# A change to a kernel

A Trainium2 kernel in raw Bass. Each change is traced through the code before it is run; then its result is given, and at the end why.

## The inputs

From the reference program:

~~~python
kernel_name = 'mk_recurrent_d1_jaxref_r4_7fabcd'
_drawn_inputs = setup_inputs
def setup_inputs(seed: int=0):
    np.random.seed(seed)
    _w = jnp.asarray
    def _L0_attn_setup():
        import jax, jax.numpy as jnp
        import numpy as np
        B, S, D = (4, 512, 256)
        SCALE = 1.0 / np.sqrt(D)
        key = jax.random.key(seed)
        k1, k2, k3 = jax.random.split(key, 3)
        x = jax.random.normal(k1, (B, S, D), dtype=jnp.float32)
        bound = 1.0 / np.sqrt(D)
        W_qk = jax.random.uniform(k2, (D, D), minval=-bound, maxval=bound, dtype=jnp.float32)
        W_v = jax.random.uniform(k3, (D, D), minval=-bound, maxval=bound, dtype=jnp.float32)
        alibi_slope = jnp.full((1,), 0.5, dtype=jnp.float32)
        return {'x': x, 'W_qk': W_qk, 'W_v': W_v, 'alibi_slope': alibi_slope}
    _L0_attn_in = _L0_attn_setup()
    def _L0_ffn_setup():
        import math
        import jax, jax.numpy as jnp
        import numpy as np
        B, S, D, F, E = (8, 512, 256, 1024, 8)
        CAPACITY_FACTOR = 1.0
        key = jax.random.key(seed)
        k1, k2, k3, k4 = jax.random.split(key, 4)
        x = jax.random.normal(k1, (B, S, D), dtype=jnp.float32)
        Wr = jax.random.normal(k2, (D, E), dtype=jnp.float32) * (1.0 / math.sqrt(D))
        W1 = jax.random.normal(k3, (E, D, F), dtype=jnp.float32) * (1.0 / math.sqrt(D))
        W2 = jax.random.normal(k4, (E, F, D), dtype=jnp.float32) * (1.0 / math.sqrt(F))
        return {'x': x, 'Wr': Wr, 'W1': W1, 'W2': W2}
    _L0_ffn_in = _L0_ffn_setup()
    _d = {'L0_attn_x': _L0_attn_in['x'], 'L0_attn_W_qk': _L0_attn_in['W_qk'], 'L0_attn_W_v': _L0_attn_in['W_v'], 'L0_attn_alibi_slope': _L0_attn_in['alibi_slope'], 'L0_ffn_Wr': _L0_ffn_in['Wr'], 'L0_ffn_W1': _L0_ffn_in['W1'], 'L0_ffn_W2': _L0_ffn_in['W2']}
    _x0 = _d['L0_attn_x']
    _d['L0_attn_x'] = jax.random.normal(jax.random.fold_in(jax.random.key(seed), 1), (2, 2048, 256), dtype=_x0.dtype)
    del _x0
    return _d
def setup_inputs(seed=0):
    import zlib
    import numpy as np
    out = dict(_drawn_inputs(seed))
    spreads = {}
    factors = {'L0_attn_W_qk': 3.262}
    for name, (base, spread) in spreads.items():
        noise = np.random.default_rng([zlib.crc32(name.encode()), seed]).standard_normal(out[name].shape)
        drawn = base * np.exp(spread * noise) if base else spread * noise
        out[name] = jnp.asarray(drawn.astype(out[name].dtype))
    for name, factor in factors.items():
        out[name] = (out[name] * factor).astype(out[name].dtype)
    return out
~~~

## The kernel

This version passes the check below. Parts that the changes do not touch are left out, as marked.

~~~python
from contextlib import ExitStack
import concourse.bass as bass
from concourse import mybir
P = 128
B, S, D = 2, 2048, 256
E, F = 8, 1024
T = B * S
CAP = T // E
KD = D // P
NT = S // P
TILES = B * NT
GT = 4
GTOK = GT * P
NG = NT // GT
GROUPS = B * NG
NF = F // P
SJ = CAP // P
ROW = D + 8
PCOL, TCOL = 0, 1
NOWHERE = float(1 << 20)
PIECE = 512
WCOLS = KD * F
PIECES = WCOLS // PIECE
X_UP = 2.0 ** 2
ACC_DOWN = 2.0 ** -8 / X_UP
W_TOP = 14
E_TOP = 4
UNDO = 2.0 ** 8
SM_SCALE = 2.0 ** -4
P_UP = 2.0 ** 14
VCOLS = D + 2
EPS = 1e-5
HALVED = 6
PICK, SPLIT, QRY, VAL = -2, -1, 0, KD
RANK = HALVED
UNITS = HALVED + 1
LATE = GROUPS - 1
REST = TILES - GT
HB = 4
NX = 3
LEAD = 2
SPLIT_AT = {1: (0, 1), 2: (2,), 3: (3,), 4: (4,), 5: (5,), 6: (6, 7)}
MAX_AT = {2: (0, 1), 3: (2, 3), 4: (4, 5), 5: (6, 7)}
F32 = mybir.dt.float32
F16 = mybir.dt.float16
I32 = mybir.dt.int32
U32 = mybir.dt.uint32
ALU = mybir.AluOpType
ACT = mybir.ActivationFunctionType
AX = mybir.AxisListType
def chunks(t):
    return t % NT // GT + 1 if 0 <= t < TILES else 0
def chunk_no(t, c):
    return sum(chunks(k) for k in range(t)) + c
def chunk_blocks(t, c):
    return GT if c < chunks(t) - 1 else t % GT + 1
def key_slot(b, g):
    return g if g else b * NG
def coming(t):
    return chunks(t + 1) if t + 1 != REST else 0
def left(t):
    return chunks(t - 1) if t != REST else 0
def layer_kernel(nc, x, w_qk, w_v, slope, w_r, w_e, out, slots, rows, tops, gates):
    with ExitStack() as ctx:
        def sb(name, shape, dt=F32):
            return ctx.enter_context(nc.sbuf_tensor(name, shape, dt))
        def sem(name):
            return ctx.enter_context(nc.semaphore(name))
        ident = sb("ident", [P, P])
        before = sb("before", [P, P], F16)
# ... lines 71 to 107 left out
        rstd = [sb(f"rstd{k}", [P, GT]) for k in range(2)]
        xT = sb("xT", [P, NG + 1, GT, 2 * KD, P], F16)
        v_h = sb("v_h", [P, NG + 1, GT, VCOLS], F16)
        even = sb("even", [P, 4 * KD])
        v_l = sb("v_l", [P, NG + 1, GT, D], F16)
        qT_h = [sb(f"qT_h{k}", [P, KD, GTOK], F16) for k in range(2)]
        qT_l = [sb(f"qT_l{k}", [P, KD, GTOK], F16) for k in range(2)]
        logits = sb("logits", [P, 2, GT, E])
        lmax = sb("lmax", [P, GT])
# ... lines 117 to 120 left out
        kmax = sb("kmax", [P, GT])
        chosen = sb("chosen", [P, GT, E], F16)
        counts = sb("counts", [P, GT + 1, E])
        place = sb("place", [P, GT, E])
# ... lines 125 to 136 left out
        sc = sb("sc", [P, 2, S])
        cmin = sb("cmin", [P, 2, NG])
        rmin = sb("rmin", [P, 2])
        rinv = sb("rinv", [P, 2])
        pT = sb("pT", [P, 2, NT, 2, P], F16)
        wsmall = sc[:, 1, 0:3 * KD * D].rearrange("p (a k n) -> p a k n", a=3, k=KD)
        raw = sb("raw", [P, 2, WCOLS])
        wraw = [sc, raw]
        w_h = [sb(f"w_h{k}", [P, 2, WCOLS], F16) for k in range(2)]
        w_l = [sb(f"w_l{k}", [P, 2, WCOLS], F16) for k in range(2)]
        pmax = sb("pmax", [P, 2, PIECES])
        wmax = sb("wmax", [P, 2])
# ... lines 149 to 151 left out
        wexp = sb("wexp", [P, 2])
        wup = [sb(f"wup{k}", [P, 2]) for k in range(2)]
        wdn = sb("wdn", [P, 2])
        ymul = [sb(f"ymul{k}", [P, 1]) for k in range(2)]
        xeT = [sb(f"xeT{k}", [P, 2 * KD, CAP], F16) for k in range(2)]
        enote = [sb(f"enote{k}", [P, SJ, ROW - D]) for k in range(2)]
        pk = [sb(f"pk{k}", [P, SJ]) for k in range(2)]
        get_idx = [sb(f"get_idx{k}", [P, SJ], U32) for k in range(2)]
        put_idx = [sb(f"put_idx{k}", [P, SJ], U32) for k in range(2)]
        hid_h = sb("hid_h", [P, HB, CAP], F16)
        hid_l = sb("hid_l", [P, HB, CAP], F16)
        gate = sb("gate", [P, SJ, D])
        wall = gate.rearrange("p j d -> p (j d)")[:, 0:2 * P]
        back = [[backs[:, j, :] for j in range(SJ)],
                [xg[j // 2].rearrange("p g d -> p (g d)")[:, j % 2 * 2 * D:(j % 2 + 1) * 2 * D] for j in range(SJ)]]
        p_rows = [sb(f"p_rows{k}", [P, GT, 2, P], F16) for k in range(2)]
        warm = sb("warm", [P, 5])
        root = sb("root", [P, GT])
        seed = [sb(f"seed{k}", [P, GT]) for k in range(2)]
        seed_sq = sb("seed_sq", [P, GT])
        seed_sqv = sb("seed_sqv", [P, GT])
        bank = [ctx.enter_context(nc.psum_tensor(f"bank{k}", [P, 512], F32)) for k in range(8)]
        sc_ps, tr_ps, pv_ps, aux = bank[0:2], bank[2:4], bank[4:6], bank[6:8]
        small_turn, small_back = bank[1][0:3, 0:P], bank[6][:, 0:3]
        x_ps = pv_ps
        w_turn, w_back = aux[0][0:2, 0:P], aux[1][:, 0:2]
        y_ps = [[bank[2 + 2 * k + j // 2][:, j % 2 * D:(j % 2 + 1) * D] for j in range(SJ)] for k in range(2)]
        x_in = [sem(f"x_in{k}") for k in range(2)]
        small_in = sem("small_in")
        slope_in = sem("slope_in")
        slots_empty = sem("slots_empty")
# ... lines 183 to 226 left out
        hi_made = sem("hi_made")
        logits_made = sem("logits_made")
        bias_rest = sem("bias_rest")
        below_made = sem("below_made")
        lexp_made = sem("lexp_made")
        chosen_made = sem("chosen_made")
        prob_set = sem("prob_set")
        slot_made = sem("slot_made")
        score_full = sem("score_full")
        score_read = sem("score_read")
        least_made = sem("least_made")
        exp_made = sem("exp_made")
        turned = sem("turned")
        pT_hi = sem("pT_hi")
        pT_lo = sem("pT_lo")
        pT_in = [sem(f"pT_in{k}") for k in range(2)]
        pv_full = sem("pv_full")
        s_made = sem("s_made")
        w_maxed = sem("w_maxed")
        w_put = sem("w_put")
        w_spread = sem("w_spread")
        w_turned = sem("w_turned")
        w_repeated = sem("w_repeated")
        w_told = sem("w_told")
        w_scaled = sem("w_scaled")
        w_hi = sem("w_hi")
        w_lo = sem("w_lo")
        idx_made = sem("idx_made")
        h_full = sem("h_full")
        h_hi = sem("h_hi")
        h_lo = sem("h_lo")
# ... lines 258 to 270 left out
        gates_e = gates.rearrange("(e j p) d -> e p j d", p=P, j=SJ)
        last_s, last_g, last_in = so[LATE % 2], so[1 - LATE % 2], xn
        slots_e = slots.rearrange("(e j p) d -> e p j d", p=P, j=SJ)
        slots_r = slots[:, 0:D].bitcast(F16).rearrange("(e r) d -> e r d", r=CAP)
        w_k = w_e.rearrange("e k p n -> e p k n")
        block = ctx.enter_context(nc.Block())
        def score_bank(t, n):
            return aux[n % 2] if t == REST else sc_ps[n % 2]
        def least(t):
            return cmin[:, t % 2, 0:1] if chunks(t) == 1 else rmin[:, t % 2:t % 2 + 1]
        def steps(t):
            return range(max(coming(t), chunks(t), left(t)))
        def last_step(t, c):
            return c == len(steps(t)) - 1
        def by_dma(t, c):
            if t in (REST - 1, TILES - 1):
                return False
            if chunks(t) == 4:
                return c == 1 if t == NT - 1 else c in ((1, 2) if t < NT else (0, 1, 2))
            return chunks(t) == 3 and c < 2
        def turn_no(t, c):
            return sum(not by_dma(k, m) for k in range(t) for m in range(chunks(k))) + sum(not by_dma(t, m) for m in range(c))
        def dma_no(t, c):
            return chunk_no(t, c) - turn_no(t, c)
        def chunk_cols(t, c):
            return slice(c * GTOK, c * GTOK + chunk_blocks(t, c) * P)
        def turned_halves(t, c):
            at = pT[:, t % 2, c * GT:c * GT + chunk_blocks(t, c), :, :]
            return at[:, :, 0, :], at[:, :, 1, :]
        def row_halves(t, c):
            k = dma_no(t, c) % 2
            return p_rows[k][:, :, 0, :], p_rows[k][:, :, 1, :]
        def in_blocks(ap):
            return ap.rearrange("p (b t) -> p b t", t=P)
        def units_after(t, c):
            g, j = t // GT + 1, t % GT
            first, last = c == 0, last_step(t, c)
            early = {0: [(1, QRY), (1, QRY + 1)], 1: [(1, VAL), (1, VAL + 1), (0, PICK)],
                     2: [(1, VAL + 2), (1, VAL + 3)], 3: [(0, RANK)] * first, 4: [(1, PICK)] * last,
                     5: [(1, RANK)] * last, 6: [(2, QRY), (2, QRY + 1)] * first + [(2, VAL), (2, VAL + 1)] * last,
                     7: [(2, VAL + 2), (2, VAL + 3)] * last, 8: [(2, PICK)] * first + [(2, RANK)] * (c == 1),
                     NT + GT: [(NG + 1, RANK)] * first}.get(t, [])
            if g >= LATE or t < 2 * GT:
                mine = []
            elif j == 0:
                mine = [QRY, QRY + 1] * last
            elif j < GT - 1:
                mine = [VAL + 2 * j - 2, VAL + 2 * j - 1] * last
            else:
                mine = [PICK] * first + [RANK] * (last and g != NG + 1)
            later = [(n, SPLIT) for n in SPLIT_TILE if (t, c) == (SPLIT_TILE[n], 1 if chunks(t) == GT else len(steps(t)) - 1)]
            end = {REST - 8: [SPLIT] * first,
                   REST - 5: [VAL, VAL + 1] * last,
                   REST - 4: [VAL + 2, VAL + 3] * first + [PICK] * (c == 1),
                   REST - 3: [RANK] * first,
                   REST - 2: [QRY, QRY + 1] * last}.get(t, [])
            return early + [(g, n) for n in mine] + later + [(LATE, n) for n in end]
        SPLIT_TILE = {2: 3, 3: 6, 4: 10, 5: 13, 6: 15}
        STATS_TILE = {4: 3, 8: 4, 11: 5, 13: 6, 14: 7}
        FIRST_MAX, FIRST_SCALE, FIRST_SPLIT = (9, 9, 9, 9, 10, 10, 10, 11), 12, (13, 13, 13, 14, 15, 20, 21, 22)
        SECOND_MAX = (25, 25, 26, 26, 26, 27, 27, 27)
        SECOND_LOAD = 23
        FIRST_ROWS = REST - 2
        in_order = [(0, n) for n in range(RANK)]
        in_order += [(g, n) for t in range(REST) for c in steps(t) for g, n in units_after(t, c) if n >= QRY]
        in_halves = [(g, n) for g, n in in_order if n < RANK]
        def unit_no(g, n):
            return in_order.index((g, n))
        def half_no(g, n):
            return in_halves.index((g, n))
        def part(n, t, c):
            tight = len(steps(t)) - (3 if coming(t) > chunks(t) else 2)
            free = [s for s in steps(t) if s != tight]
            calm = [s for s in free if PICK not in [m for _, m in units_after(t, s)]] or free
            return [k for k in range(n) if calm[k * len(calm) // n] == c]
        def ahead_of_low(t, c):
            return 0 < c == chunks(t) < coming(t)
        def share(tiles, t, c):
            at = [q for q in range(2 * PIECES) if tiles[q] == t]
            return [at[k] for k in part(len(at), t, c)]
        def piece(q):
            return q // PIECES, slice(q % PIECES * PIECE, (q % PIECES + 1) * PIECE)
        def var_to(g):
            return 1 if g == 0 else g + 2
        def tile_rows(g, h):
            return xT[:, g, 2 * h:2 * h + 2, 0:KD, :], xT[:, g, 2 * h:2 * h + 2, KD:2 * KD, :]
        def turned_tiles(h):
            return x_ps[h][:, :].rearrange("p (j k t) -> p j k t", j=2, k=KD)
        def made_to(g):
            return g * GT + GT if g < 2 else GT + GT + g - 1
        def rows_to(g):
            return g - 1
        def turned_to(g):
            return ((g - 2) // NX + 1) * GT * 16
        def apart(eng):
            eng.sem_inc(passed, 1)
        @block.sync
        def _(sp):
# ... lines 369 to 372 left out
            def spread(e):
                sp.wait_ge(w_maxed, e + 1)
                sp.dma_start(tops[e, 0:2 * P].rearrange("(p m) -> p m", m=2), wmax[:, :]).then_inc(w_put, 16)
                sp.wait_ge(w_put, e * 16 + 16)
                sp.dma_start(wall[:, :], tops[e, 0:2 * P].partition_broadcast(P)).then_inc(w_spread, 16)
            def turn(g):
                at = key_slot(g // NG, g % NG)
                if g > NG:
                    sp.wait_ge(score_full, chunk_no(NT, 0))
                for j in range(GT):
                    sp.wait_ge(xn_lo, rows_to(g))
                    sp.dma_start_transpose(xT[:, at, j, :, :], halves[g % NX][:, j, :]).then_inc(xT_in[g % NX], 16)
            def rows_of(g):
                sp.wait_ge(xT_lo, 2 * g + 2)
                for j in range(GT):
                    sp.dma_start_transpose(halves[g][:, j, :].rearrange("p (b d) -> p b d", d=P),
                                           xT[:, g, j, :, :].rearrange("p b t -> p (b t)")).then_inc(rows_back[g], 16)
            def group_out(g):
                k, n = g % 2, (g // 2 + 1) * 16
                sp.wait_ge(x_in[k], n)
                sp.dma_start(out_g[g], xg[k][:, :, :]).then_inc(out_first[k], 16)
                sp.dma_start(rows_g[g][:, :, 0:D], xg[k][:, :, :]).then_inc(rows_x[k], 16)
            def group_in(g):
                k, n = g % 2, (g // 2 + 1) * 16
                sp.wait_ge(xn_made, made_to(g))
                sp.wait_ge(out_first[k], n)
                sp.wait_ge(rows_x[k], n)
                sp.dma_start(xg[k][:, :, :], x_g[g + 2]).then_inc(x_in[k], 16)
            def group_s(g):
                sp.wait_ge(s_made, g * GT + GT)
                sp.dma_start(rows_g[g][:, :, D:2 * D], so[g % 2][:, :, :]).then_inc(rows_s[g % 2], 16)
            def next_rows(e):
                k = e % 2
                if e >= 2:
                    sp.wait_ge(h_full, (e - 1) * NF)
                    sp.wait_ge(idx_made, e - 1)
                sp.dma_start(enote[k][:, :, :], slots_e[e][:, :, D:ROW]).then_inc(enote_in[k], 16)
                sp.dma_start_transpose(xeT[k][:, :, :], slots_r[e]).then_inc(xeT_in[k], 16)
            def chunk_turn(t, c):
                i = dma_no(t, c)
                sp.wait_ge(pT_lo, chunk_no(t, c) + 1)
                sp.wait_ge(pv_full, t - 1)
                sp.dma_start_transpose(pT[:, t % 2, c * GT:c * GT + GT, :, :].rearrange("p b h t -> p (b h) t"),
                                       p_rows[i % 2][:, :, :, :].rearrange("p b h t -> p (b h t)")
                                       ).then_inc(pT_in[i % 2], 16)
            def next_weights(e):
                k = e % 2
                sp.wait_ge(w_lo, (e - 1) * 2 * PIECES)
                sp.dma_start(wraw[k][:, :, :], w_k[e]).then_inc(w_in[k], 16)
            sp.wait_ge(small_in, 48)
            group_out(0)
            group_in(0)
            rows_of(0)
            for t in range(REST):
                g = t // GT
                if t % GT == 0 and g + 1 < LATE and g + 1 != NG + 1:
                    group_out(g + 1)
                if t % GT == 1:
                    if g + 1 <= NG:
                        group_in(g + 1)
                    if g:
                        group_s(g - 1)
                if t == 1:
                    rows_of(1)
                if t == 5:
                    sp.dma_start(raw[:, :, :], w_k[0]).then_inc(w_in[1], 16)
                if t == SPLIT_TILE[NG + 1]:
                    group_out(NG + 1)
                for c in steps(t):
                    if by_dma(t, c):
                        chunk_turn(t, c)
                if t == SPLIT_TILE[NG + 1]:
                    group_in(NG + 1)
                for n in (*SPLIT_TILE, LATE):
                    if t == {5: 14, LATE: REST - 8}.get(n, SPLIT_TILE.get(n)):
                        turn(n)
                if t == FIRST_SCALE - 1:
                    spread(0)
                if t == SECOND_LOAD:
                    sp.wait_ge(w_lo, 2 * PIECES)
                    sp.dma_start(raw[:, :, :], w_k[1]).then_inc(w_in[1], 16)
                if t == FIRST_ROWS:
                    for k in range(NX):
                        sp.wait_ge(slots_out[k], len(range(k, GROUPS, NX)) * GT * 16)
                    next_rows(0)
                    next_rows(1)
            spread(1)
            sp.wait_ge(turned, turn_no(REST, 0))
            sp.wait_ge(pT_lo, chunk_no(REST, 0))
            sp.dma_start(sc[:, :, :], w_k[2]).then_inc(w_in[0], 16)
            group_s(LATE - 1)
            def gates_out(e):
                sp.wait_ge(gate_made, (e + 1) * SJ + 2 * SJ)
                sp.dma_start(gates_e[e], gate[:, :, :]).then_inc(gates_put, 16)
            for e in range(E):
# ... lines 468 to 471 left out
                if e == E - 2:
                    sp.wait_ge(xn_lo, rows_to(LATE))
                    sp.dma_start(last_in[:, :, :], x_g[LATE]).then_inc(last_x, 16)
                gates_out(e)
            for t in range(REST, TILES):
                for c in steps(t):
                    if by_dma(t, c):
                        chunk_turn(t, c)
            for j in range(GT):
                if j < 2:
                    sp.wait_ge(mixed_pool, j + 1)
                else:
                    sp.wait_ge(mixed_dve, j - 1)
                sp.dma_start(out_g[LATE][:, j, :], last_s[:, j, :]).then_inc(out_last, 16)
            sp.wait_ge(out_last, GT * 16)
        @block.gpsimd
# ... lines 488 to 490 left out
            def step(ins):
                count[0] += 1
                ins.then_inc(pool_step, 1)
            def settle():
                pool.wait_ge(pool_step, count[0])
# ... lines 496 to 517 left out
            def refined(g, near):
                k = g % 2
                step(g_.tensor_tensor(sq[:, :], near[:, :], near[:, :], ALU.mult))
                settle()
                step(g_.tensor_tensor(sqv[:, :], sq[:, :], var[k][:, :], ALU.mult))
                settle()
                step(g_.tensor_scalar(newton[:, :], sqv[:, :], -0.5, 1.5, ALU.mult, ALU.add))
                settle()
                g_.tensor_tensor(rstd[k][:, :], newton[:, :], near[:, :], ALU.mult).then_inc(rstd_made, 1)
            def inverse(g):
                pool.wait_ge(var_made, var_to(g))
                pool.wait_ge(rstd_made, g)
                step(g_.tensor_tensor(rec[:, :], var[g % 2][:, :], power[:, :], ALU.pow))
                settle()
                refined(g, rec)
            def slope_bias(cols):
                return g_.tensor_scalar(bias[:, cols], bias[:, cols], bias_mul[:, 0:1], 1.0, ALU.mult, ALU.mult)
            def normed(g):
                pool.wait_ge(rstd_made, g + 1)
                if g == 2:
                    pool.wait_ge(x_turned, 4)
                else:
                    pool.wait_ge(xn_lo, rows_to(g - 1))
                for j in range(GT):
                    last = g_.tensor_scalar(xn[:, j, :], xg[g % 2][:, j, :], mv[g % 2][:, j, 0:1],
                                            rstd[g % 2][:, j:j + 1], ALU.subtract, ALU.mult)
                last.then_inc(xn_made, 1)
# ... lines 545 to 602 left out
            def fetch(e, k, j):
                g_.indirect_dma_start(
                    back[k][j][:, :], None, rows[:, :],
                    bass.IndirectOffsetOnAxis(ap=get_idx[k][:, j:j + 1], axis=0)).then_inc(back_in[j], 16)
# ... lines 607 to 615 left out
            def put(e, k, j):
                pool.wait_ge(done_made, e * SJ + j + 1 + SJ)
                apart(pool)
                g_.indirect_dma_start(
                    out[:, :], bass.IndirectOffsetOnAxis(ap=put_idx[k][:, j:j + 1], axis=0),
                    back[k][j][:, 0:D], None, bounds_check=REST * P - 1, oob_is_err=False
                    ).then_inc(out_put[j], 16)
            def put_landed(e):
                for j in range(SJ):
                    pool.wait_ge(out_put[j], e * 16 + 16)
                pool.sem_inc(put_over, 1)
# ... lines 627 to 662 left out
        def _(dve):
            v = nc.vector
            count = [0]
            def step(ins):
                count[0] += 1
                ins.then_inc(dve_step, 1)
                dve.wait_ge(dve_step, count[0])
            def norm_stats(g, tiles):
                k = g % 2
                if 0 in tiles:
                    dve.wait_ge(x_in[k], (g // 2 + 1) * 16)
                for j in tiles:
                    last = v.bn_stats(stats[:, j, :], xg[k][:, j, :])
                if tiles:
                    step(last)
            def norm_var(g):
                if g >= 2:
                    dve.wait_ge(xn_made, made_to(g - 2))
                for j in range(GT):
                    last = v.bn_aggr(mv[g % 2][:, j, :], stats[:, j, :])
                step(last)
                v.tensor_scalar(var[g % 2][:, :], mv[g % 2][:, :, 1], EPS, None, ALU.add).then_inc(var_made, 1)
            def normed(g, j):
                dve.wait_ge(rstd_made, g + 1)
                if g:
                    dve.wait_ge(x_turned, j // 2 + 1)
                v.tensor_scalar(xn[:, j, :], xg[g][:, j, :], mv[g][:, j, 0:1], rstd[g][:, j:j + 1],
                                ALU.subtract, ALU.mult).then_inc(xn_made, 1)
            def split(g):
                k = g % NX
                if g >= NX:
                    dve.wait_ge(slots_out[k], g // NX * GT * 16)
                    if g - NX >= 2:
                        dve.wait_ge(xT_in[k], turned_to(g - NX))
                dve.wait_ge(xn_hi, rows_to(g))
                v.scalar_tensor_tensor(xn_l[k][:, :, :], xn[:, :, :], X_UP, xn_h[k][:, :, :],
                                       ALU.mult, ALU.subtract).then_inc(xn_lo, 1)
            def turned_low(g, h):
                dve.wait_ge(xT_hi, 2 * g + h + 1)
                hi, lo = tile_rows(g, h)
                v.scalar_tensor_tensor(lo, turned_tiles(h), X_UP, hi, ALU.mult, ALU.subtract).then_inc(xT_lo, 1)
# ... lines 704 to 708 left out
            def scales(top, exp, up, dn, bits=W_TOP):
                step(v.tensor_scalar(exp, top, 2.0 ** -100, None, ALU.max))
                step(v.tensor_scalar(exp.bitcast(I32), exp.bitcast(I32), 0x7F800000, None, ALU.bitwise_and))
                step(v.tensor_scalar(up.bitcast(I32), exp.bitcast(I32), float((2 * 127 + bits) << 23), -1.0,
                                     ALU.subtract, ALU.mult))
                step(v.tensor_scalar(dn.bitcast(I32), exp.bitcast(I32), float(bits << 23), None, ALU.subtract))
            def started(ins):
                count[0] += 1
                ins.then_inc(dve_step, 1)
                return count[0]
# ... lines 719 to 742 left out
            def query_weights():
                dve.wait_ge(small_hi, 1)
                v.scalar_tensor_tensor(wqk_l[:, :, :], wsmall[:, 0], small_up[:, 0:1], wqk_h[:, :, :],
                                       ALU.mult, ALU.subtract).then_inc(ready, 1)
            def value_weights():
                dve.wait_ge(small_hi, 2)
                v.scalar_tensor_tensor(wvr_l[:, :, D:D + E], wsmall[:, 2, :, 0:E], small_up[:, 2:3],
                                       wvr_h[:, :, D:D + E], ALU.mult, ALU.subtract)
                for k in range(KD):
                    dve.wait_ge(small_hi, 3 + k)
                    last = v.scalar_tensor_tensor(wvr_l[:, k, 0:D], tr_ps[k][:, 0:D], small_up[:, 1:2],
                                                  wvr_h[:, k, 0:D], ALU.mult, ALU.subtract)
                last.then_inc(values_ready, 1)
# ... lines 756 to 815 left out
            def low(t, c):
                n, w = chunk_no(t, c), chunk_blocks(t, c) * P
                dve.wait_ge(pT_hi, n + 1)
                if by_dma(t, c):
                    hi, lo = row_halves(t, c)
                    p = sc[:, t % 2, chunk_cols(t, c)]
                else:
                    hi, lo = turned_halves(t, c)
                    p = tr_ps[n % 2][:, 0:w]
                v.scalar_tensor_tensor(lo, in_blocks(p), P_UP, hi, ALU.mult, ALU.subtract).then_inc(pT_lo, 1)
# ... lines 826 to 841 left out
            def largest(buf, q):
                m, cols = piece(q)
                last = v.tensor_reduce(pmax[:, m, q % PIECES:q % PIECES + 1], buf[:, m, cols], AX.X, ALU.max,
                                       apply_absolute_value=True)
                if q == 2 * PIECES - 1:
                    step(last)
                    v.tensor_reduce(wmax[:, :], pmax[:, :, :], AX.X, ALU.max).then_inc(w_maxed, 1)
            def repeat_top(e):
                dve.wait_ge(w_turned, e - 1)
                step(v.tensor_reduce(wrow[:, :], w_turn, AX.X, ALU.max))
                v.tensor_copy(wrep[:, :], wrow[:, 0:1].to_broadcast([2, P])).then_inc(w_repeated, 1)
            def scale(e, k):
                if e < 2:
                    dve.wait_ge(w_spread, e * 16 + 16)
                    step(v.tensor_reduce(wtop[:, :], wall[:, :].rearrange("p (q m) -> p m q", m=2), AX.X, ALU.max))
                    scales(wtop[:, :], wexp[:, :], wup[k][:, :], wdn[:, :], E_TOP)
                else:
                    dve.wait_ge(w_told, e - 1)
                    scales(w_back, wexp[:, :], wup[k][:, :], wdn[:, :], E_TOP)
                v.tensor_scalar(ymul[k][:, :], wdn[:, 0:1], wdn[:, 1:2], 1.0 / X_UP, ALU.mult, ALU.mult
                                ).then_inc(w_scaled, 1)
            def split_low(buf, e, k, q):
                m, cols = piece(q)
                dve.wait_ge(w_hi, e * 2 * PIECES + q + 1)
                v.scalar_tensor_tensor(w_l[k][:, m, cols], buf[:, m, cols], wup[k][:, m:m + 1], w_h[k][:, m, cols],
                                       ALU.mult, ALU.subtract).then_inc(w_lo, 1)
            def take_rows(e):
                k = e % 2
                dve.wait_ge(enote_in[k], e // 2 * 16 + 16)
                dve.wait_ge(w_scaled, e + 1)
                if e:
                    dve.wait_ge(put_over, e)
                v.tensor_scalar(pk[k][:, :], enote[k][:, :, PCOL], ymul[k][:, 0:1], None, ALU.mult)
                v.tensor_scalar(get_idx[k][:, :], enote[k][:, :, TCOL], float(REST * P - 1), None, ALU.min)
                v.tensor_copy(put_idx[k][:, :], enote[k][:, :, TCOL]).then_inc(idx_made, 1)
            def hidden(m, f):
                dve.wait_ge(h_hi, m + 1)
                v.scalar_tensor_tensor(hid_l[:, f % HB, :], sc_ps[f % 2][:, :], 0.0, hid_h[:, f % HB, :],
                                       ALU.max, ALU.subtract).then_inc(h_lo, 1)
# ... lines 881 to 953 left out
            def expert(e):
                k, o, more, far = e % 2, 1 - e % 2, e + 1 < E, e + 2 < E
                for f in range(NF):
# ... lines 957 to 963 left out
                    if more:
                        if f == 0 and e:
                            repeat_top(e + 1)
                        if f == min(SPLIT_AT):
                            scale(e + 1, o)
                        for q in SPLIT_AT.get(f, ()):
                            split_low(wraw[o], e + 1, o, q)
                    if far:
                        if f == min(MAX_AT):
                            dve.wait_ge(w_in[k], e // 2 * 16 + (48 if k else 16))
                        for q in MAX_AT.get(f, ()):
                            largest(wraw[k], q)
            for e in range(E):
                expert(e)
            for t in range(REST, TILES):
                tile(t)
                if t == REST + 2:
                    dve.wait_ge(last_gates, GT * 16)
                    step(v.tensor_scalar(last_g[:, 2:GT, :], last_g[:, 2:GT, :], value_mul[:, 0:1], None, ALU.mult))
            finish(TILES - 1)
        @block.scalar
        def _(act):
            a_ = nc.scalar
            act.dma_start(wsmall[:, 1], w_v.rearrange("(k p) n -> p k n", p=P)).then_inc(small_in, 16)
            act.dma_start(xg[0][:, :, :], x_g[0]).then_inc(x_in[0], 16)
            act.wait_ge(small_in, 48)
            act.dma_start(xg[1][:, :, :], x_g[1]).then_inc(x_in[1], 16)
            act.wait_ge(consts_made, 1)
            def split(g):
                k = g % NX
                if g >= NX:
                    act.wait_ge(slots_out[k], g // NX * GT * 16)
                    if g - NX >= 2:
                        act.wait_ge(xT_in[k], turned_to(g - NX))
                act.wait_ge(xn_made, made_to(g))
                a_.activation(xn_h[k][:, :, :], xn[:, :, :], ACT.Copy, scale=X_UP).then_inc(xn_hi, 1)
            def chance(g):
                act.wait_ge(below_made, g + 1)
                a_.activation(lexp[:, :, :], below[:, :, :], ACT.Exp).then_inc(lexp_made, 1)
            def unit(g, n):
# ... lines 1004 to 1008 left out
                u = unit_no(g, n)
                a, at = aux[u % 2], key_slot(g // NG, g % NG)
                act.wait_ge(aux_full, u + 1)
                if n < VAL:
                    a_.activation(qT_h[g % 2][:, n - QRY, :], a[:, :], ACT.Copy, scale=ACC_DOWN).then_inc(hi_made, 1)
                else:
                    if g >= 2 and n == VAL:
                        act.wait_ge(below_made, g - 1)
                    a_.activation(logits[:, g % 2, n - VAL, :], a[:, D:D + E], ACT.Copy, scale=logit_mul[:, 0:1]
                                  ).then_inc(logits_made, 1)
                    a_.activation(v_h[:, at, n - VAL, 0:D], a[:, 0:D], ACT.Copy, scale=ACC_DOWN).then_inc(hi_made, 1)
            def probs(t, cs):
                k = t % 2
                act.wait_ge(least_made, t + 1)
                for c in cs:
                    cols = slice(c * GTOK, c * GTOK + chunk_blocks(t, c) * P)
                    a_.activation(sc[:, k, cols], sc[:, k, cols], ACT.Exp, bias=least(t), scale=-1.0
                                  ).then_inc(exp_made, 1)
            def high(t, c):
                n, w = chunk_no(t, c), chunk_blocks(t, c) * P
                if by_dma(t, c):
                    i = dma_no(t, c)
                    act.wait_ge(exp_made, n + 1)
                    if i >= 2:
                        act.wait_ge(pT_in[i % 2], i // 2 * 16)
                    hi, _ = row_halves(t, c)
                    p = sc[:, t % 2, chunk_cols(t, c)]
                else:
                    act.wait_ge(turned, turn_no(t, c) + 1)
                    hi, _ = turned_halves(t, c)
                    p = tr_ps[n % 2][:, 0:w]
                a_.activation(hi, in_blocks(p), ACT.Copy, scale=P_UP).then_inc(pT_hi, 1)
            def split_high(buf, e, k, q):
                m, cols = piece(q)
                act.wait_ge(w_scaled, e + 1)
                a_.activation(w_h[k][:, m, cols], buf[:, m, cols], ACT.Copy, scale=wup[k][:, m:m + 1]
                              ).then_inc(w_hi, 1)
            def hidden(m, f):
                act.wait_ge(h_full, m + 1)
                a_.activation(hid_h[:, f % HB, :], sc_ps[f % 2][:, :], ACT.Relu).then_inc(h_hi, 1)
            def small_highs():
                a_.activation(wvr_h[:, :, D:D + E], wsmall[:, 2, :, 0:E], ACT.Copy, scale=small_up[:, 2:3]
                              ).then_inc(small_hi, 1)
                for k in range(KD):
                    act.wait_ge(wv_turned, k + 1)
                    a_.activation(wvr_h[:, k, 0:D], tr_ps[k][:, 0:D], ACT.Copy, scale=small_up[:, 1:2]
                                  ).then_inc(small_hi, 1)
            def turned_high(g, h):
                act.wait_ge(x_turned, 2 * g + h + 1)
                hi, _ = tile_rows(g, h)
                a_.activation(hi, turned_tiles(h), ACT.Copy, scale=X_UP).then_inc(xT_hi, 1)
            def roots(g):
                act.wait_ge(var_made, var_to(g))
                a_.activation(root[:, :], var[g][:, :], ACT.Sqrt).then_inc(root_made, 1)
            def mean(j):
                act.wait_ge(x_in[1], 16)
                a_.activation(so[0][:, j, :], xg[1][:, j, :], ACT.Copy, scale=1.0 / D, accum_out=mv[1][:, j, 0:1]
                              ).then_inc(mean_made, 1)
            def square(j):
                act.wait_ge(mean_made, j - 1)
                a_.activation(so[1][:, j, :], xg[1][:, j, :], ACT.Square, bias=mv[1][:, j, 0:1], scale=-1.0,
                              accum_out=mv[1][:, j, 1:2]).then_inc(square_made, 1)
# ... lines 1071 to 1073 left out
            square(2)
            act.wait_ge(small_scaled, 1)
            a_.activation(wqk_h[:, :, :], wsmall[:, 0], ACT.Copy, scale=small_up[:, 0:1]).then_inc(small_hi, 1)
            mean(3)
            turned_high(0, 0)
            turned_high(0, 1)
            square(3)
            act.dma_start(slots.rearrange("(k p) r -> p k r", p=P),
                          empty[:, :].unsqueeze(1).to_broadcast([P, T // P, ROW])).then_inc(slots_empty, 16)
            small_highs()
# ... lines 1084 to 1113 left out
            for t in range(REST):
                tile(t)
            act.wait_ge(consts_made, 1)
            a_.activation(warm[:, 0:1], empty[:, 0:1], ACT.Silu)
            for f in range(LEAD):
                hidden(f, f)
            def expert(e):
                k, o, more = e % 2, 1 - e % 2, e + 1 < E
                for f in range(NF):
# ... lines 1123 to 1130 left out
                    if more:
                        for q in SPLIT_AT.get(f, ()):
                            split_high(wraw[o], e + 1, o, q)
                act.wait_ge(idx_made, e + 1)
                if e:
                    act.wait_ge(gates_put, e * 16)
                for j in range(SJ):
                    act.wait_ge(y_full, e * (SJ // 2) + j // 2 + 1)
                    act.wait_ge(done_made, e * SJ + SJ)
                    a_.activation(gate[:, j, :], y_ps[k][j], ACT.Silu, scale=pk[k][:, j:j + 1]).then_inc(gate_made, 1)
            for e in range(E):
# ... lines 1142 to 1145 left out
        def _(pe):
            def product(ps, a_h, a_l, b_h, b_l, first, last, shared=False):
                pe.matmul(ps, a_h, b_h, start=first, stop=False, skip_group_check=shared)
                pe.matmul(ps, a_h, b_l, start=False, stop=False, skip_group_check=shared)
                return pe.matmul(ps, a_l, b_h, start=False, stop=last, skip_group_check=shared)
            def unit(g, n):
# ... lines 1152 to 1155 left out
                if u >= 2:
                    pe.wait_ge(aux_read, u - 1)
                if n == (VAL if g == LATE else QRY):
                    if g < 2:
                        pe.wait_ge(xT_lo, 2 * g + 2 if g else 1)
# ... lines 1161 to 1164 left out
                if n < VAL:
                    cols = slice((n - QRY) * P, (n - QRY + 1) * P)
                    for j in [slice(0, 2), slice(2, GT)] if g == 0 else [slice(0, GT)]:
                        if g == 0 and j.start:
                            pe.wait_ge(xT_lo, 2)
                        for d in range(KD):
# ... lines 1171 to 1191 left out
            def score(t, c):
                n, m, w, g = chunk_no(t, c), chunk_blocks(t, c), chunk_blocks(t, c) * P, t // GT
                at = key_slot(t // NT, c)
                if c == 0 and t % GT == 0:
                    pe.wait_ge(aux_read, unit_no(g, VAL - 1) + 1)
                if n >= 2:
                    pe.wait_ge(score_read, n - 1)
                rows_ = slice(t % GT * P, (t % GT + 1) * P)
                for d in range(KD):
                    last = product(score_bank(t, n)[:, 0:w], qT_h[g % 2][:, d, rows_], qT_l[g % 2][:, d, rows_],
                                   xT[:, at, 0:m, d, :], xT[:, at, 0:m, KD + d, :], d == 0, d == KD - 1)
                last.then_inc(score_full, 1)
            def turn(t, c):
                n = chunk_no(t, c)
                pe.wait_ge(exp_made, n + 1)
                if n >= 2:
                    pe.wait_ge(pT_lo, n - 1)
                for q in range(chunk_blocks(t, c)):
                    col = c * GTOK + q * P
                    last = pe.transpose(tr_ps[n % 2][:, q * P:(q + 1) * P], sc[:, t % 2, col:col + P], ident[:, :])
                last.then_inc(turned, 1)
            def values(t, c):
                n, at = chunk_no(t, c), key_slot(t // NT, c)
                if by_dma(t, c):
                    i = dma_no(t, c)
                    pe.wait_ge(pT_in[i % 2], i // 2 * 16 + 16)
                else:
                    pe.wait_ge(pT_lo, n + 1)
                if c == chunks(t) - 1:
                    pe.wait_ge(aux_read, unit_no(t // GT, VAL + t % GT) + 1)
                if c == 0 and t >= 2:
                    pe.wait_ge(s_made, t - 1)
                for q in range(chunk_blocks(t, c)):
                    kb = c * GT + q
                    p_h, p_l = pT[:, t % 2, kb, 0, :], pT[:, t % 2, kb, 1, :]
                    pe.matmul(pv_ps[t % 2][:, 0:D + 1], p_h, v_h[:, at, q, 0:D + 1],
                              start=kb == 0, stop=False)
                    pe.matmul(pv_ps[t % 2][:, 0:D], p_h, v_l[:, at, q, :], start=False, stop=False)
                    last = pe.matmul(pv_ps[t % 2][:, 0:D + 1], p_l, v_h[:, at, q, 0:D + 1],
                                     start=False, stop=kb == t % NT)
                if c == chunks(t) - 1:
                    last.then_inc(pv_full, 1)
            def up(e, f, k, first=False):
                if f == 0:
                    pe.wait_ge(w_lo, e * 2 * PIECES + PIECES)
                    pe.wait_ge(xeT_in[k], e // 2 * 16 + 16)
                if not first:
                    pe.wait_ge(h_lo, e * NF + f - 1)
                for d in range(KD):
                    cols = slice(d * F + f * P, d * F + (f + 1) * P)
                    last = product(sc_ps[f % 2][:, :], w_h[k][:, 0, cols], w_l[k][:, 0, cols],
                                   xeT[k][:, d, :], xeT[k][:, KD + d, :], d == 0, d == KD - 1)
                last.then_inc(h_full, 1)
            def down(e, f, k, tiles=range(SJ)):
                if f == 0:
                    pe.wait_ge(w_lo, (e + 1) * 2 * PIECES)
                    pe.wait_ge(gate_made, (e + 1) * SJ)
                pe.wait_ge(h_lo, e * NF + f + 1)
                cols = slice(f * D, (f + 1) * D)
                for j in tiles:
                    rows_ = slice(j * P, (j + 1) * P)
                    last = product(y_ps[k][j], hid_h[:, f % HB, rows_], hid_l[:, f % HB, rows_],
                                   w_h[k][:, 1, cols], w_l[k][:, 1, cols], f == 0 and j % 2 == 0, f == NF - 1, True)
                    if f == NF - 1 and j % 2:
                        last.then_inc(y_full, 1)
            def warm_up(n):
                for _ in range(n):
                    pe.matmul(sc_ps[0][:, :], ones[:, :], before[:, :].unsqueeze(1).to_broadcast([P, 4, P]),
                              start=True, stop=True)
            def turn_x(g, h):
                if g:
                    pe.wait_ge(xT_lo, h + 1)
                for j in range(2):
                    pe.wait_ge(xn_made, g * GT + 2 * h + j + 1)
                    for d in range(KD):
                        at = (j * KD + d) * P
                        last = pe.transpose(x_ps[h][:, at:at + P], xn[:, 2 * h + j, d * P:(d + 1) * P], ident[:, :])
                last.then_inc(x_turned, 1)
# ... lines 1270 to 1294 left out
            def tile(t):
                for c in steps(t):
                    if c < coming(t):
                        score(t + 1, c)
                    if c < left(t):
                        values(t - 1, c)
                    if c < chunks(t) and not by_dma(t, c):
                        turn(t, c)
                    for g, n in units_after(t, c):
                        unit(g, n)
# ... lines 1305 to 1348 left out
def kernel(**inputs):
# ... lines 1350 to 1352 left out
    def plain(name):
        return np.ascontiguousarray(np.asarray(inputs[name]))
# ... lines 1355 to 1362 left out
    args = [nc.dram_tensor(n, a.shape, mybir.dt.from_np(a.dtype), kind="ExternalInput").ap()
            for n, a in arrays.items()]
    args.append(nc.dram_tensor("out_0", (T, D), F32, kind="ExternalOutput").ap())
    args.append(nc.dram_tensor("slots", (T, ROW), F32).ap())
    args.append(nc.dram_tensor("rows", (REST * P, 2 * D), F32).ap())
    args.append(nc.dram_tensor("tops", (E + 1, 3 * P), F32).ap())
    args.append(nc.dram_tensor("gates", (T, D), F32).ap())
# ... lines 1370 to 1373 left out
~~~

## The check

Each version is built for the chip and then run in the instruction-level simulator with its race detector on. The run must end, and the outputs must be finite and agree with the reference within bounds. A version can fail by a data race, a semaphore race, a deadlock, NaN or inf, wrong values, a read of memory that it has not written, or a refusal by the build. The simulator fills memory that was never written with NaN and refuses most reads of bytes that still belong to an earlier tile.

## Change 1, to the kernel above

~~~diff
--- before.py
+++ after.py
@@ -164,7 +164,8 @@
         wall = gate.rearrange("p j d -> p (j d)")[:, 0:2 * P]
         back = [[backs[:, j, :] for j in range(SJ)],
                 [xg[j // 2].rearrange("p g d -> p (g d)")[:, j % 2 * 2 * D:(j % 2 + 1) * 2 * D] for j in range(SJ)]]
-        p_rows = [sb(f"p_rows{k}", [P, GT, 2, P], F16) for k in range(2)]
+        p_rows = [sb(f"p_rows{k}", [P, GT, 2, P], F16) for k in range(NX - 1)]
+        p_rows += [hid_h[:, HB - 2:HB, :].rearrange("p f t -> p (f t)").rearrange("p (b h t) -> p b h t", b=GT, h=2)]
         warm = sb("warm", [P, 5])
         root = sb("root", [P, GT])
         seed = [sb(f"seed{k}", [P, GT]) for k in range(2)]
@@ -239,7 +240,7 @@
         turned = sem("turned")
         pT_hi = sem("pT_hi")
         pT_lo = sem("pT_lo")
-        pT_in = [sem(f"pT_in{k}") for k in range(2)]
+        pT_in = [[sem(f"pT_in{k}_{c}") for c in range(NG)] for k in range(2)]
         pv_full = sem("pv_full")
         s_made = sem("s_made")
         w_maxed = sem("w_maxed")
@@ -283,22 +284,25 @@
         def last_step(t, c):
             return c == len(steps(t)) - 1
         def by_dma(t, c):
-            if t in (REST - 1, TILES - 1):
+            if chunk_blocks(t, c) < GT:
                 return False
-            if chunks(t) == 4:
-                return c == 1 if t == NT - 1 else c in ((1, 2) if t < NT else (0, 1, 2))
-            return chunks(t) == 3 and c < 2
+            if t < NT:
+                return c == 1 if t == NT - 1 else c in {3: (0, 1), 4: (1, 2)}.get(chunks(t), ())
+            return c in {REST - 1: (0,), TILES - 1: (0, 1)}.get(t, steps(t) if t >= NT + GT else ())
         def turn_no(t, c):
             return sum(not by_dma(k, m) for k in range(t) for m in range(chunks(k))) + sum(not by_dma(t, m) for m in range(c))
         def dma_no(t, c):
             return chunk_no(t, c) - turn_no(t, c)
+        in_rows = [(t, c) for t in range(TILES) for c in range(chunks(t)) if by_dma(t, c)]
+        def landed(t, c):
+            return sum(by_dma(k, c) for k in range(t % 2, t + 1, 2)) * 16
         def chunk_cols(t, c):
             return slice(c * GTOK, c * GTOK + chunk_blocks(t, c) * P)
         def turned_halves(t, c):
             at = pT[:, t % 2, c * GT:c * GT + chunk_blocks(t, c), :, :]
             return at[:, :, 0, :], at[:, :, 1, :]
         def row_halves(t, c):
-            k = dma_no(t, c) % 2
+            k = dma_no(t, c) % NX
             return p_rows[k][:, :, 0, :], p_rows[k][:, :, 1, :]
         def in_blocks(ap):
             return ap.rearrange("p (b t) -> p b t", t=P)
@@ -326,6 +330,7 @@
                    REST - 2: [QRY, QRY + 1] * last}.get(t, [])
             return early + [(g, n) for n in mine] + later + [(LATE, n) for n in end]
         SPLIT_TILE = {2: 3, 3: 6, 4: 10, 5: 13, 6: 15}
+        TURN_TILE = {2: 3, 3: 6, 4: 11, 5: 15, 6: 15, LATE: REST - 8}
         STATS_TILE = {4: 3, 8: 4, 11: 5, 13: 6, 14: 7}
         FIRST_MAX, FIRST_SCALE, FIRST_SPLIT = (9, 9, 9, 9, 10, 10, 10, 11), 12, (13, 13, 13, 14, 15, 20, 21, 22)
         SECOND_MAX = (25, 25, 26, 26, 26, 27, 27, 27)
@@ -409,12 +414,12 @@
                 sp.dma_start(enote[k][:, :, :], slots_e[e][:, :, D:ROW]).then_inc(enote_in[k], 16)
                 sp.dma_start_transpose(xeT[k][:, :, :], slots_r[e]).then_inc(xeT_in[k], 16)
             def chunk_turn(t, c):
-                i = dma_no(t, c)
+                k = dma_no(t, c) % NX
                 sp.wait_ge(pT_lo, chunk_no(t, c) + 1)
                 sp.wait_ge(pv_full, t - 1)
                 sp.dma_start_transpose(pT[:, t % 2, c * GT:c * GT + GT, :, :].rearrange("p b h t -> p (b h) t"),
-                                       p_rows[i % 2][:, :, :, :].rearrange("p b h t -> p (b h t)")
-                                       ).then_inc(pT_in[i % 2], 16)
+                                       p_rows[k][:, :, :, :].rearrange("p b h t -> p (b h t)")
+                                       ).then_inc(pT_in[t % 2][c], 16)
             def next_weights(e):
                 k = e % 2
                 sp.wait_ge(w_lo, (e - 1) * 2 * PIECES)
@@ -443,8 +448,8 @@
                         chunk_turn(t, c)
                 if t == SPLIT_TILE[NG + 1]:
                     group_in(NG + 1)
-                for n in (*SPLIT_TILE, LATE):
-                    if t == {5: 14, LATE: REST - 8}.get(n, SPLIT_TILE.get(n)):
+                for n in TURN_TILE:
+                    if t == TURN_TILE[n]:
                         turn(n)
                 if t == FIRST_SCALE - 1:
                     spread(0)
@@ -1027,10 +1032,10 @@
             def high(t, c):
                 n, w = chunk_no(t, c), chunk_blocks(t, c) * P
                 if by_dma(t, c):
-                    i = dma_no(t, c)
                     act.wait_ge(exp_made, n + 1)
-                    if i >= 2:
-                        act.wait_ge(pT_in[i % 2], i // 2 * 16)
+                    if dma_no(t, c) >= NX:
+                        b, m = in_rows[dma_no(t, c) - NX]
+                        act.wait_ge(pT_in[b % 2][m], landed(b, m))
                     hi, _ = row_halves(t, c)
                     p = sc[:, t % 2, chunk_cols(t, c)]
                 else:
@@ -1213,8 +1218,7 @@
             def values(t, c):
                 n, at = chunk_no(t, c), key_slot(t // NT, c)
                 if by_dma(t, c):
-                    i = dma_no(t, c)
-                    pe.wait_ge(pT_in[i % 2], i // 2 * 16 + 16)
+                    pe.wait_ge(pT_in[t % 2][c], landed(t, c))
                 else:
                     pe.wait_ge(pT_lo, n + 1)
                 if c == chunks(t) - 1:
~~~

### Trace

1. The hunks, in order.
 - `p_rows`: two own buffers remain, and a third becomes a view of `hid_h[:, 2:4, :]`.
 - `pT_in`: 2 semaphores become 8, indexed by tile parity and chunk.
 - `by_dma`: a new set of chunks turned by DMA. `in_rows` and `landed` are new, and `row_halves` takes its slot modulo NX = 3.
 - `TURN_TILE` replaces the inline table: group 4 moves from tile 10 to 11, group 5 from 14 to 15.
 - `chunk_turn` uses slot modulo 3 and increments `pT_in[t % 2][c]`.
 - `high` and `values` wait on the new semaphores.

2. Shape of the view. `hid_h` is [128, 4, 512] F16. Slots 2 and 3 give 1024 elements per partition, and b=4, h=2, t=128 is also 1024. The flatten is contiguous, so the transpose source is the same shape as for the other two buffers. SBUF does not grow. The six added semaphores cannot be totalled against the 256 on the core, of which some are reserved, because some declarations are left out.

3. The new `by_dma`, with NT=16, REST=28, TILES=32 and `chunks(t) = t % 16 // 4 + 1`.
 - Tiles 8 to 11 give c=0,1; 12 to 14 give c=1,2; 15 gives c=1.
 - Tiles 20 to 22 give c=0; tiles 23 to 26 give c=0,1; 27 gives c=0.
 - Tiles 28 to 30 give c=0,1,2; 31 gives c=0,1.
 - Row numbers: tiles 8–11 are 0–7, 12–14 are 8–13, 15 is 14, 20–22 are 15–17, 23 is 18,19, 24 is 20,21, 25 is 22,23, 26 is 24,25, 27 is 26.

4. Those lists assumed c < chunks(t). Is `by_dma` asked about larger c? The sync queue runs `for c in steps(t): if by_dma(t, c): chunk_turn(t, c)`, and `steps(t)` is `range(max(coming(t), chunks(t), left(t)))`. At tile 23, coming = chunks(24) = 3, chunks = 2 and left = 2, so c reaches 2. `chunk_blocks(23, 2)`: 2 < 1 is false, so it returns 23 % 4 + 1 = 4. The guard `< GT` does not reject it. The last line then tests 2 in `steps(23)` = range(3), which is true. The old rule rejected it, since chunks(23) is neither 3 nor 4.

5. Other tiles of this kind. At 20, 21 and 22, c beyond chunks gives 1, 2 or 3 blocks and is rejected. Tiles 27 and 31 use explicit tuples, as does 11; tile 15 tests `c == 1`. Tile 19 has the empty tuple. Only (23, 2) is extra.

6. What does `chunk_turn(23, 2)` do? `chunk_no(23, 2)` equals `chunk_no(24, 0)`, so it waits for `pT_lo` of chunk (24, 0). `dma_no(23, 2)` equals dma_no(24, 0) = 20, slot 2. It waits `pv_full >= 22`, then transposes `p_rows[2]` into `pT[:, 1, 8:12]` and adds 16 to `pT_in[1][2]`. Afterwards the proper (24, 0) transpose reads the same slot into `pT[:, 0, 0:4]`.

7. Does this hang? The sync queue stands at tile 23 until `low(24, 0)`. That needs slot 2 free: row 20 waits for row 17, (22, 0), issued earlier. Values of tile 23 need (23, 0) and (23, 1), issued just before. The load at SECOND_LOAD is first wanted at SECOND_MAX tile 25. No cycle appears in the printed lines.

8. Do the counts agree? `landed` calls the same `by_dma` over k, so `landed(29, 2)` counts tiles 13, 23 and 29: 48. The sync queue issues exactly those three on `pT_in[1][2]`. The count matches, so no wait starves.

9. Who orders the extra write to `pT[:, 1, 8:12]`? Chunk (25, 2) has 2 blocks and is not by DMA, so `high(25, 2)` and `low(25, 2)` write `pT[:, 1, 8:10]` through `turned_halves`, and the PE reads them in `values(25, 2)`, which waits `pT_lo` and not `pT_in`. A wait on `pT_in[1][2]` above the 16 left by (13, 2) is needed. Its users are `values(13, 2)`, `values(29, 2)` and the `high` whose row lies three after (13, 2) or (29, 2). None above 16 comes before tile 29. ACT's wait in `high(25, 2)` is on `turned`, which follows exps and PE transposes, not on that DMA's semaphore.

10. Could the later (24, 0) transpose carry the order? Row 23, (25, 1), reuses slot 2 and waits `pT_in[0][0]` for `landed(24, 0)`. That proves (24, 0) landed, not (23, 2). The Trainium skill's DMA page states that two DMAs through one engine or queue are not ordered in completion, and only the full semaphore count tells that data has landed. So the extra transfer's read of `p_rows[2]` is also unordered against ACT's write of row 23 there. Both accesses are races in the happens-before sense, on every schedule, even if the extra data usually lands first.

11. The same test on the proper rows. In `high`, row i waits for row i−3 through `in_rows`, which omits (23, 2). Rows 19, 20 and 21 wait for 16, 17 and 18: (21, 0), (22, 0) and (23, 0). Each semaphore belongs to one parity and chunk, and `chunk_turn` waits `pv_full >= t - 1`, so tile t−2's values have run, behind their own landing wait, before the next increment. Two proper transfers never mix on one semaphore.

12. The `hid_h` alias. Row 26, (27, 0), sits in slot 2. `hidden(2, 2)` overwrites `hid_h` slot 2 after `h_full >= 3`, so `values(27, 0)` must come before `up(0, 2)` on the PE; that placement is in left-out lines. At the tail, ACT's expert 7 waits `y_full` for the last `down`, which covers the `hid_h` reads before tile 28's `high`, provided the tile calls follow as in the other engines.

13. `TURN_TILE`. Group 4's first query unit is at tile 12's last step, behind the turn at sync tile 11. Group 5's is at tile 16, behind 15. `turn(5)` waits `score_full >= chunk_no(16, 0)`, which the PE reaches in tile 14. These moves delay but do not invert anything printed.

14. Weighing. The extra transpose (23, 2) is certain to be issued, reads initialised rows and writes finite data, so neither NaN nor a hang is expected. Its landing is awaited by nobody before tile 25 writes the same `pT` blocks and the same `p_rows` slot. The forecast is a data race reported there; the doubt is whether the detector counts queue order as order.

Verdict before the run: it fails with a data race (chance of passing: 25 in 100).

### Result

The version passed the check.

## Why change 1 passed

A near version was refused by the build:

~~~text
AssertionError: ran out of SBUF while allocating tensor p_rows2 (dt.float16[128, 4, 2, 128]); need 2048B, have 1056B (base=228288, top=229344)
  line 1371, in kernel: layer_kernel(nc, *args)
  line 167, in layer_kernel: p_rows = [sb(f"p_rows{k}", [P, GT, 2, P], F16) for k in range(NX)]
  line 66, in sb: return ctx.enter_context(nc.sbuf_tensor(name, shape, dt))
~~~

From that version to this one (the hunks that bear on the fault; 2 others are left out):

~~~diff
--- before.py
+++ after.py
@@ -165,5 +165,6 @@
         back = [[backs[:, j, :] for j in range(SJ)],
                 [xg[j // 2].rearrange("p g d -> p (g d)")[:, j % 2 * 2 * D:(j % 2 + 1) * 2 * D] for j in range(SJ)]]
-        p_rows = [sb(f"p_rows{k}", [P, GT, 2, P], F16) for k in range(NX)]
+        p_rows = [sb(f"p_rows{k}", [P, GT, 2, P], F16) for k in range(NX - 1)]
+        p_rows += [hid_h[:, HB - 2:HB, :].rearrange("p f t -> p (f t)").rearrange("p (b h t) -> p b h t", b=GT, h=2)]
         warm = sb("warm", [P, 5])
         root = sb("root", [P, GT])
@@ -293,4 +294,7 @@
         def dma_no(t, c):
             return chunk_no(t, c) - turn_no(t, c)
+        in_rows = [(t, c) for t in range(TILES) for c in range(chunks(t)) if by_dma(t, c)]
+        def landed(t, c):
+            return sum(by_dma(k, c) for k in range(t % 2, t + 1, 2)) * 16
         def chunk_cols(t, c):
             return slice(c * GTOK, c * GTOK + chunk_blocks(t, c) * P)
@@ -411,10 +415,10 @@
                 sp.dma_start_transpose(xeT[k][:, :, :], slots_r[e]).then_inc(xeT_in[k], 16)
             def chunk_turn(t, c):
-                i = dma_no(t, c)
+                k = dma_no(t, c) % NX
                 sp.wait_ge(pT_lo, chunk_no(t, c) + 1)
                 sp.wait_ge(pv_full, t - 1)
                 sp.dma_start_transpose(pT[:, t % 2, c * GT:c * GT + GT, :, :].rearrange("p b h t -> p (b h) t"),
-                                       p_rows[i % NX][:, :, :, :].rearrange("p b h t -> p (b h t)")
-                                       ).then_inc(pT_in[i % NX], 16)
+                                       p_rows[k][:, :, :, :].rearrange("p b h t -> p (b h t)")
+                                       ).then_inc(pT_in[t % 2][c], 16)
             def next_weights(e):
                 k = e % 2
@@ -1029,8 +1033,8 @@
                 n, w = chunk_no(t, c), chunk_blocks(t, c) * P
                 if by_dma(t, c):
-                    i = dma_no(t, c)
                     act.wait_ge(exp_made, n + 1)
-                    if i >= NX:
-                        act.wait_ge(pT_in[i % NX], i // NX * 16)
+                    if dma_no(t, c) >= NX:
+                        b, m = in_rows[dma_no(t, c) - NX]
+                        act.wait_ge(pT_in[b % 2][m], landed(b, m))
                     hi, _ = row_halves(t, c)
                     p = sc[:, t % 2, chunk_cols(t, c)]
~~~

The tight place was space. The near version allocated `for k in range(NX)`, and the build stopped at `p_rows2`: "need 2048B, have 1056B". Here `range(NX - 1)` allocates two buffers, and the third is a view of `hid_h[:, HB - 2:HB, :]`: 2 x 512 F16 values, the same 2048 bytes per partition, already allocated.

The view must not meet the hidden layer. Before the experts, `for f in range(LEAD)` fills only slots 0 and 1, while the view holds 2 and 3. `hidden` for f = 2 waits `h_full`; the PE's place for that product against `values(27, 0)` is in left-out lines. Afterwards ACT's last gate waits `y_full` for 16, so the last `down` has read `hid_h` before row 29, chunk (28, 2), writes slot 2, provided ACT's tile 28 follows its experts; those lines are left out.

The new rule also issues a surplus transpose, (23, 2). Row 23, chunk (25, 1), reuses its slot and waits through `landed(24, 0)`, 80, for the next transpose on the sync queue, which has the same shapes; only the plain load of `raw` at SECOND_LOAD is issued between them. By the Trainium skill's DMA page, a semaphore increment lands only after every earlier write from that SDMA engine. With the same engines on both, the surplus has landed too. That the detector uses this order is likely; no message shows it.

On a chip. No chip run of this version is shown, and a pass in the simulator leaves that open.

The trace in hindsight. Step 10 went wrong. It says the (24, 0) landing "proves (24, 0) landed, not (23, 2)" and calls the races certain "on every schedule". It took the page's rule that data descriptors may finish out of order and left out the other half: the semaphore increment is a strongly ordered write, behind every earlier write of that engine. The page's example of completion out of order is a later DMA on fewer engines. Both transposes come from one `chunk_turn`, on one queue, with equal shapes, so equal engine counts follow if transposes choose engines as copies do, which the page does not spell out.

Step 9 looked only at waits on `pT_in[1][2]` and at the `turned` wait in `high(25, 2)`. `high(25, 1)` waits on `pT_in[0][0]` and precedes `high(25, 2)` on ACT, since `pT_hi` counts chunks in order; the `low` that follows waits `pT_hi`. Step 14 repeats the error: the landing that it calls "awaited by nobody" is covered by that wait in `high(25, 1)`, given equal engines.

Steps 4 to 8 recount correctly: (23, 2) is issued, is in the passing version, and `landed(29, 2)` is 48. Step 12 missed that `LEAD` explains the choice of slots 2 and 3.

To carry over. When a DMA has no waiter of its own, check whether a later DMA of the same shape on the same queue is waited for in full before its bytes are reused: its strongly ordered increments cover the earlier writes of the engines it uses, and no others.
